# A change to a kernel

A Trainium2 kernel in raw Bass. Each change is traced through the code before it is run; then its result is given, and at the end why.

## The inputs

From the reference program:

~~~python
kernel_name = 'mk_gnn_ffn_d1_gnn_r8_f16b9f'
~~~

The reference program's inputs, by name, type and shape:

~~~text
x: float32 [6250, 256]
src: int32 [100000]
dst: int32 [100000]
edge_weight1: float32 [100000, 1]
L0_gnn_W_src: float32 [256, 256]
L0_gnn_W_dst: float32 [256, 256]
L0_gnn_att_src: float32 [4, 64]
L0_gnn_att_dst: float32 [4, 64]
L0_gnn_bias: float32 [256]
L0_gnn_ln_gamma: float32 [256]
L0_gnn_ln_beta: float32 [256]
L0_gnn_prelu_w: float32 [256]
L0_ffn_Wg: float32 [256, 8]
L0_ffn_bg: float32 [8]
L0_ffn_bias: float32 [8]
L0_ffn_W1: float32 [8, 256, 512]
L0_ffn_b1: float32 [8, 512]
L0_ffn_W2: float32 [8, 512, 256]
L0_ffn_b2: float32 [8, 256]
~~~

## The kernel

This version passes the check below. Parts that the changes do not touch are left out, as marked.

~~~python
import numpy as np
import concourse.bass as bass
from concourse import mybir
from contextlib import ExitStack
F32 = mybir.dt.float32
F32R = mybir.dt.float32r
I32 = mybir.dt.int32
I16 = mybir.dt.int16
BF16 = mybir.dt.bfloat16
ALU = mybir.AluOpType
ACT = mybir.ActivationFunctionType
AX = mybir.AxisListType
P = 128
N, D = 6250, 256
E = 100000
HEADS, HC = 4, 64
NEG_SLOPE, LN_EPS = 0.2, 1e-5
TILES = -(-N // P)
NP_ = TILES * P
PAD_NODE = NP_ - 1
CH = 7
CHUNKS = TILES // CH
ET = 8
SUP = ET * P
NSUP = -(-E // SUP)
EP = NSUP * SUP
ROW = D + HEADS
KD = D // P
NX, HID = 8, 512
KH = HID // P
GT = 4
GROUPS = TILES // GT
PARTS = 3
SLOTS = 4
TINY = 1e-30
assert TILES % CH == 0 and NSUP % SLOTS == 2 and TILES - GROUPS * GT == 1
def hold(engine, semaphore, value, passed):
    engine.wait_ge(semaphore, value)
    engine.sem_inc(passed, 1)
def build_program(nc, x, src_idx, dst_part, dst_row, W_src, W_dst, att_src, att_dst, bias, ln_gamma, ln_beta,
# ... lines 41 to 43 left out
    table = nc.dram_tensor("h_src_table", [NP_, ROW], F32).ap()
    table_tiles = table.rearrange("(t p) c -> p t c", p=P)
    bounds_dram = nc.dram_tensor("bounds_dram", [NSUP, 2], I32).ap()
    dst16 = nc.dram_tensor("dst16", [NSUP, SUP], I16).ap()
    x1_dram = nc.dram_tensor("x1_dram", [NP_, D], F32).ap()
    x1_tiles = x1_dram.rearrange("(t p) d -> p t d", p=P)
    whole = ExitStack()
    with whole:
        def sb(name, shape, dt=F32, ctx=whole):
            return ctx.enter_context(nc.sbuf_tensor(name, shape, dt))
        def ps(name, shape, ctx):
            return ctx.enter_context(nc.psum_tensor(name, shape, F32))
        def sem(name):
            return whole.enter_context(nc.semaphore(name))
# ... lines 58 to 61 left out
        sp_passed, dve_passed, pe_passed, pool_passed = sem("sp_passed"), sem("dve_passed"), sem("pe_passed"), sem("pool_passed")
        acc_ctx = ExitStack()
        with acc_ctx:
            acc = sb("acc", [P, TILES + 1, ROW], F32, acc_ctx)
            edge_ctx = ExitStack()
            node_id = sb("node_id", [P, TILES], F32, edge_ctx)
            col_id = sb("col_id", [P, P], F32, edge_ctx)
            node_parts = sb("node_parts", [P, TILES, PARTS * 2 * HEADS], BF16, edge_ctx)
            block_base = sb("block_base", [P, TILES], F32, edge_ctx)
            dst_f = sb("dst_f", [P, NSUP * ET], F32, edge_ctx)
            with ExitStack() as c:
# ... lines 73 to 93 left out
                lohi = sb("lohi", [NSUP, 2], F32, c)
                lohi_i = sb("lohi_i", [NSUP, 2], I32, c)
                node_id_i = sb("node_id_i", [P, TILES], I32, c)
                col_id_i = sb("col_id_i", [P, P], I32, c)
                ps_T = ps("ps_T", [P, 2, 512], c)
                ps_h = ps("ps_h", [P, 2, 512], c)
                dst_in, rows16_ready, dst16_out = sem("dst_in"), sem("rows16_ready"), sem("dst16_out")
                x_in, w_in, rows_in, table_out = sem("x_in"), sem("w_in"), sem("rows_in"), sem("table_out")
# ... lines 102 to 108 left out
                def _(sp):
                    sp.dma_start(rows[:], dst_row).then_inc(rows_in, 16)
                    sp.dma_start(dst_i[:], dst_part).then_inc(dst_in, 16)
                    with sp.Fori(0, CHUNKS) as g:
                        sp.dma_start(xs[:, bass.ds(g * CH, CH), :], x_tiles[:, bass.ds(g * CH, CH), :]).then_inc(x_in, 16)
                        hold(sp, x_in, g * 16 + 16, sp_passed)
                    sp.wait_ge(rows16_ready, 1)
                    sp.dma_start(dst16, rows16[:]).then_inc(dst16_out, 16)
                    sp.wait_ge(dst16_out, 16)
                    hold(sp, lohi_ready, 1, sp_passed)
                    sp.dma_start(bounds_dram, lohi_i[:]).then_inc(bounds_in, 16)
                    hold(sp, bounds_in, 16, sp_passed)
                    sp.dma_start(bounds[:], bounds_dram[None, :, :]).then_inc(bounds_in, 16)
                    hold(sp, bounds_in, 32, sp_passed)
                    with sp.Fori(0, CHUNKS) as g:
                        hold(sp, h_out, g * CH + CH + 1, sp_passed)
                        sp.dma_start(table_tiles[:, bass.ds(g * CH, CH), :], hs[:, bass.ds(g * CH, CH), :]).then_inc(table_out, 16)
                    hold(sp, table_out, 16 * CHUNKS, sp_passed)
                @block.scalar
                def _(act):
                    act.dma_start(w_aug[:, :, 0:D], W_src.rearrange("(k p) n -> p k n", p=P)).then_inc(w_in, 16)
                    act.dma_start(w_dst[:], W_dst.rearrange("(k p) n -> p k n", p=P)).then_inc(w_in, 16)
                    act.dma_start(att_b[:, 0, :], att_src.partition_broadcast(P)).then_inc(w_in, 16)
                    act.dma_start(att_b[:, 1, :], att_dst.partition_broadcast(P)).then_inc(w_in, 16)
                    act.wait_ge(consts, 1)
                    with act.Fori(0, CHUNKS) as g:
                        act.wait_ge(stats_ready, g + 1)
                        nc.scalar.activation(sd[:], meanvar[:, :, 1], ACT.Sqrt,
                                             bias=eps[:]).then_inc(sd_ready, 1)
                    with act.Fori(0, CHUNKS) as g:
                        act.wait_ge(rstd_ready, g + 1)
                        for j in range(CH):
                            t = g * CH + j
                            act.wait_ge(xT_done, t + 1)
                            nc.scalar.activation(xn[:, j, :], xs[:, bass.ds(t, 1), :], ACT.Identity,
                                                 bias=nmr[:, bass.ds(t, 1)], scale=rstd[:, bass.ds(t, 1)]).then_inc(xn_ready, 1)
                            act.wait_ge(xT_done, t + CH + 1)
                            act.wait_ge(h_done, t + 1)
                            nc.scalar.copy(xnT[:, j, :, :], ps_T[:, j % 2, 0:D]).then_inc(xT_ready, 1)
                @block.gpsimd
                def _(pool):
                    nc.gpsimd.memset(ident[:], 0.0)
                    nc.gpsimd.memset(eps[:], LN_EPS)
                    nc.gpsimd.iota(node_id_i[:], pattern=[[P, TILES]], base=0, channel_multiplier=1)
                    nc.gpsimd.iota(col_id_i[:], pattern=[[1, P]], base=0, channel_multiplier=0)
                    pool.drain()
                    nc.gpsimd.tensor_copy(node_id[:], node_id_i[:])
                    nc.gpsimd.tensor_copy(col_id[:], col_id_i[:])
                    nc.gpsimd.affine_select(out=ident[:], in_=ident[:], compare_op=ALU.not_equal, fill=1.0, base=0,
                                            pattern=[[-1, P]], channel_multiplier=1)
                    pool.drain()
                    nc.gpsimd.memset(gmax_all[:], 0.0).then_inc(consts, 1)
                    nc.gpsimd.memset(acc[:], 0.0)
                    pool.wait_ge(consts, 1)
                    pool.wait_ge(gmax_ready, 1)
                    nc.gpsimd.partition_all_reduce(gmax_all[:], gmax[:], P, bass.bass_isa.ReduceOp.max).then_inc(gmax_done, 1)
                @block.vector
                def _(dve):
                    dve.sem_inc(h_out, 1)
                    dve.wait_ge(w_in, 64)
                    for side, w in ((0, w_aug[:, :, 0:D]), (1, w_dst[:])):
                        nc.vector.tensor_tensor(prod[:], w, att_b[:, side, :].unsqueeze(1).to_broadcast([P, KD, D]), ALU.mult)
                        dve.drain()
                        lo = D + side * HEADS
                        nc.vector.tensor_reduce(w_aug[:, :, lo:lo + HEADS], prod[:].rearrange("p k (h c) -> p k h c", h=HEADS),
                                                AX.X, ALU.add)
                        dve.drain()
                    nc.vector.memset(gmax[:], 0.0).then_inc(w_ready, 1)
# ... lines 177 to 183 left out
                    dve.drain()
                    nc.vector.tensor_scalar(lohi_i[:, 1:2], lohi_i[:, 1:2], 1, None, ALU.add).then_inc(lohi_ready, 1)
                    nc.vector.tensor_copy(rows16[:], rows[:]).then_inc(rows16_ready, 1)
                    dve.wait_ge(dst_in, 16)
                    nc.vector.tensor_copy(dst_f[:], dst_i[:])
                    dve.wait_ge(consts, 1)
                    nc.vector.tensor_scalar(block_base[:], node_id[:], node_id[:, 0:1], None, ALU.subtract)
                    with dve.Fori(0, CHUNKS) as g:
                        dve.wait_ge(x_in, g * 16 + 16)
                        for j in range(CH):
# ... lines 194 to 201 left out
                        nc.vector.scalar_tensor_tensor(out=nmr[:, bass.ds(g * CH, CH)], in0=meanvar[:, :, 0],
                                                       scalar=-1.0, in1=rstd[:, bass.ds(g * CH, CH)], op0=ALU.mult,
                                                       op1=ALU.mult).then_inc(rstd_ready, 1)
                    with dve.Fori(0, CHUNKS) as g:
                        for j in range(CH):
                            t = g * CH + j
                            dve.wait_ge(h_done, t + CH + 1)
                            nc.vector.tensor_copy(hs[:, bass.ds(t, 1), :], ps_h[:, j % 2, 0:ROW])
                            nc.vector.tensor_copy(node_tab[:, bass.ds(t, 1), 0:HEADS],
                                                  ps_h[:, j % 2, ROW:ROW + HEADS]).then_inc(h_out, 1)
                    dve.drain()
                    nc.vector.tensor_reduce(gmax[:], hs[:, :, D:ROW].rearrange("p t h -> p h t"), AX.X, ALU.max).then_inc(gmax_ready, 1)
                    dve.wait_ge(gmax_done, 1)
                    nc.vector.tensor_tensor(shift_z[:], node_tab[:, :, 0:HEADS],
                                            gmax_all[:].unsqueeze(1).to_broadcast([P, TILES, HEADS]), ALU.add)
                    dve.drain()
                    nc.vector.scalar_tensor_tensor(out=node_tab[:, :, HEADS:2 * HEADS], in0=shift_z[:], scalar=NEG_SLOPE,
# ... lines 219 to 227 left out
                    nc.vector.tensor_tensor(part[2], left[:], part[1], ALU.subtract)
                @block.tensor
                def _(pe):
                    pe.sem_inc(xT_done, CH)
                    pe.sem_inc(h_done, CH)
                    pe.wait_ge(consts, 1)
                    pe.wait_ge(w_ready, 1)
                    with pe.Fori(0, CHUNKS) as g:
                        for j in range(CH):
                            t = g * CH + j
                            pe.wait_ge(xn_ready, t + 1)
                            for k in range(KD):
                                i = nc.tensor.transpose(ps_T[:, j % 2, k * P:(k + 1) * P], xn[:, j, k * P:(k + 1) * P], ident[:])
                            i.then_inc(xT_done, 1)
                            pe.wait_ge(xT_ready, t + 1)
                            pe.wait_ge(h_out, t + 1 if j == 0 else t)
                            for k in range(KD):
                                i = nc.tensor.matmul(ps_h[:, j % 2, 0:D + 2 * HEADS], xnT[:, j, k, :], w_aug[:, k, :],
                                                     start=(k == 0), stop=(k == KD - 1))
                            i.then_inc(h_done, 1)
            with edge_ctx:
                with ExitStack() as c:
                    msg = sb("msg", [P, SLOTS, ET, ROW], F32, c)
                    idx = sb("idx", [P, SLOTS, ET], I32, c)
                    row_b = sb("row_b", [P, 2, SUP], I16, c)
                    sel_n = sb("sel_n", [P, 2, SUP // 2], BF16, c)
                    sel_e = sb("sel_e", [P, 2, ET // 2, P], F32, c)
                    edge_tab = sb("edge_tab", [P, ET, 2 * HEADS], F32, c)
                    score = sb("score", [P, 2, ET, HEADS], F32, c)
                    zeros = sb("zeros", [1, PARTS * ET * 2 * HEADS], BF16, c)
                    ps_tab = ps("ps_tab", [P, 2, 512], c)
                    ps_agg = ps("ps_agg", [P, 512], c)
                    idx_in = [sem(f"idx_in{u}") for u in range(SLOTS)]
                    gathered = [sem(f"gathered{u}") for u in range(SLOTS)]
                    row_in = [sem(f"row_in{u}") for u in range(2)]
                    row_used, zeros_ready = sem("row_used"), sem("zeros_ready")
                    seln_ready = [sem(f"seln_ready{h}") for h in range(2)]
                    seln_used = [sem(f"seln_used{h}") for h in range(2)]
                    tab_done, tab_out = sem("tab_done"), sem("tab_out")
                    score_ready, p_ready, msg_ready, msg_used = sem("score_ready"), sem("p_ready"), sem("msg_ready"), sem("msg_used")
                    sele_ready = [sem(f"sele_ready{h}") for h in range(2)]
                    sele_used = [sem(f"sele_used{h}") for h in range(2)]
                    added = sem("added")
                    block = c.enter_context(nc.Block())
                    HALF = ET // 2
                    TURNS = (NSUP - 2) // SLOTS
                    def steps(engine, step):
                        with engine.Fori(0, TURNS) as i:
                            for u in range(SLOTS):
                                step(i * SLOTS + u, u, i, True)
                        for u in range(2):
                            step(TURNS * SLOTS + u, u, TURNS, u == 0)
                    def load_bounds(engine, regs, s):
                        engine.load(regs, bounds[0:1, bass.ds(s, 1), :] if not isinstance(s, int) else bounds[0:1, s, :])
                    def block_range(engine, regs):
                        return engine.snap(regs[0], min_val=0, max_val=TILES - 1), engine.snap(regs[1], min_val=1, max_val=TILES)
                    @block.sync
                    def _(sp):
                        for u in range(SLOTS):
                            sp.dma_start(idx[:, u, :], src_idx[u]).then_inc(idx_in[u], 16)
                        for u in range(2):
                            sp.dma_start(row_b[:, u, :], dst16[u:u + 1, :].partition_broadcast(P)).then_inc(row_in[u], 16)
                        with sp.Fori(0, (NSUP - SLOTS - 2) // SLOTS) as i:
                            for u in range(SLOTS):
                                s = i * SLOTS + u
                                hold(sp, row_used, s + 1, sp_passed)
                                sp.dma_start(row_b[:, u % 2, :], dst16[bass.ds(s + 2, 1), :].partition_broadcast(P)).then_inc(row_in[u % 2], 16)
                                hold(sp, gathered[u], i * (16 * ET) + 16 * ET, sp_passed)
                                sp.dma_start(idx[:, u, :], src_idx[bass.ds(s + SLOTS, 1)].rearrange("a p r -> (a p) r")).then_inc(idx_in[u], 16)
                        for s in range(NSUP - SLOTS - 2, NSUP - 2):
                            sp.wait_ge(row_used, s + 1)
                            sp.dma_start(row_b[:, s % 2, :], dst16[s + 2:s + 3, :].partition_broadcast(P)).then_inc(row_in[s % 2], 16)
                            if s + SLOTS < NSUP:
                                sp.wait_ge(gathered[s % SLOTS], (s // SLOTS + 1) * 16 * ET)
                                sp.dma_start(idx[:, s % SLOTS, :], src_idx[s + SLOTS]).then_inc(idx_in[s % SLOTS], 16)
                    @block.gpsimd
                    def _(pool):
                        def step(s, u, i, more):
                            pool.wait_ge(idx_in[u], i * 16 + 16)
                            hold(pool, msg_used, s + 1, pool_passed)
                            for r in range(ET):
                                nc.gpsimd.indirect_dma_start(
                                    out=msg[:, u, r, :], out_offset=None, in_=table,
                                    in_offset=bass.IndirectOffsetOnAxis(ap=idx[:, u, r:r + 1], axis=0)
                                ).then_inc(gathered[u], 16)
                        steps(pool, step)
                    @block.scalar
                    def _(act):
                        def weigh(s, u):
                            act.wait_ge(score_ready, s + 1)
                            nc.scalar.activation(msg[:, u, :, D:ROW], score[:, u % 2, :, :], ACT.Exp).then_inc(p_ready, 1)
                        def step(s, u, i, more):
                            if more:
                                weigh(s + 1, (u + 1) % SLOTS)
                        weigh(0, 0)
                        steps(act, step)
                    @block.vector
                    def _(dve):
                        nc.vector.memset(zeros[:], 0.0)
                        nc.vector.memset(ps_agg[:], 0.0)
                        dve.drain().then_inc(zeros_ready, 1)
                        npair, epair, b_prev = (dve.alloc_register(n) for n in ("npair", "epair", "b_prev"))
                        now, nxt = ([dve.alloc_register(f"{n}{k}") for k in range(2)] for n in ("now", "next"))
                        dve.reg_mov(npair, 1)
                        dve.reg_mov(epair, 1)
                        dve.reg_mov(b_prev, TILES)
                        def select_nodes(s, u, i, regs):
                            lo, end = block_range(dve, regs)
                            hold(dve, row_in[u % 2], (s // 2 if isinstance(s, int) else i * (SLOTS // 2) + u // 2) * 16 + 16, dve_passed)
                            with dve.Fori(lo, end) as b:
                                n = dve.snap(npair)
                                for h in range(2):
                                    dve.wait_ge(seln_used[h], n)
                                    nc.vector.tensor_scalar(sel_n[:, h, :], row_b[:, u % 2, h * (SUP // 2):(h + 1) * (SUP // 2)],
                                                            node_id[:, bass.ds(b, 1)], None, ALU.is_equal).then_inc(seln_ready[h], 1)
                                dve.reg_add(npair, npair, 1)
                            dve.drain().then_inc(row_used, 1)
                        def scores(s, u, i):
                            sc = score[:, u % 2, :, :]
                            dve.wait_ge(tab_done, s + 1)
                            nc.vector.tensor_reduce(edge_tab[:], ps_tab[:, u % 2, 0:PARTS * ET * 2 * HEADS].rearrange(
                                "p (r k c) -> p r c k", r=ET, k=PARTS), AX.X, ALU.add).then_inc(tab_out, 1)
                            dve.drain()
                            dve.wait_ge(gathered[u], i * (16 * ET) + 16 * ET)
                            nc.vector.tensor_tensor(sc, msg[:, u, :, D:ROW], edge_tab[:, :, 0:HEADS], ALU.add)
                            dve.drain()
                            nc.vector.scalar_tensor_tensor(out=sc, in0=sc, scalar=NEG_SLOPE, in1=sc, op0=ALU.mult, op1=ALU.max)
                            dve.drain()
                            nc.vector.tensor_tensor(sc, sc, edge_tab[:, :, HEADS:2 * HEADS], ALU.subtract).then_inc(score_ready, 1)
                        def add_last():
                            b = dve.snap(b_prev, min_val=0, max_val=TILES)
                            nc.vector.tensor_tensor(acc[:, bass.ds(b, 1), :], acc[:, bass.ds(b, 1), :],
                                                    ps_agg[:, 0:ROW].unsqueeze(1), ALU.add).then_inc(added, 1)
                        def step(s, u, i, more):
                            nu, ni = (u + 1) % SLOTS, i + (u + 1) // SLOTS
                            if more:
                                load_bounds(dve, nxt, s + 1)
                                select_nodes(s + 1, nu, ni, nxt)
                            dve.wait_ge(p_ready, s + 1)
                            h4 = msg[:, u, :, 0:D].rearrange("p r (h c) -> p r h c", h=HEADS)
                            nc.vector.tensor_tensor(h4, h4, msg[:, u, :, D:ROW].unsqueeze(3).to_broadcast([P, ET, HEADS, HC]),
                                                    ALU.mult).then_inc(msg_ready, 1)
                            if more:
                                scores(s + 1, nu, ni)
                            lo, end = block_range(dve, now)
                            with dve.Fori(lo, end) as b:
                                n = dve.snap(epair)
                                for h in range(2):
                                    dve.wait_ge(sele_used[h], n)
                                    if h == 1:
                                        add_last()
                                    dst = dst_f[:, bass.ds(s * ET + h * HALF, HALF)]
                                    nc.vector.scalar_tensor_tensor(
                                        out=sel_e[:, h, :, :], in0=col_id[:].unsqueeze(1).to_broadcast([P, HALF, P]),
                                        scalar=block_base[:, bass.ds(b, 1)], in1=dst.unsqueeze(2).to_broadcast([P, HALF, P]),
                                        op0=ALU.add, op1=ALU.is_equal).then_inc(sele_ready[h], 1)
                                dve.reg_add(epair, epair, 1)
                                dve.reg_mov(b_prev, b)
                            if more:
                                for k in range(2):
                                    dve.reg_mov(now[k], nxt[k])
                        load_bounds(dve, now, 0)
                        select_nodes(0, 0, 0, now)
                        scores(0, 0, 0)
                        steps(dve, step)
                        n = dve.snap(epair)
                        dve.wait_ge(sele_used[1], n)
                        add_last()
                    @block.tensor
                    def _(pe):
                        for h in range(2):
                            pe.sem_inc(seln_used[h], 1)
                            pe.sem_inc(sele_used[h], 1)
                        pe.sem_inc(msg_used, SLOTS)
                        pe.sem_inc(tab_out, 2)
                        pe.wait_ge(zeros_ready, 1)
                        npair, epair = pe.alloc_register("npair"), pe.alloc_register("epair")
                        now, nxt = ([pe.alloc_register(f"{n}{k}") for k in range(2)] for n in ("now", "next"))
                        pe.reg_mov(npair, 1)
                        pe.reg_mov(epair, 1)
                        W = PARTS * 2 * HEADS
                        def tables(s, u, regs):
                            lo, end = block_range(pe, regs)
                            pe.wait_ge(tab_out, s + 1)
                            bank = ps_tab[:, u % 2, 0:ET * W]
                            nc.tensor.matmul(bank, zeros[:, 0:P], zeros[:], start=True, stop=False)
                            with pe.Fori(lo, end) as b:
                                n = pe.snap(npair)
                                for h in range(2):
                                    pe.wait_ge(seln_ready[h], n)
                                    for r in range(HALF):
                                        at = (h * HALF + r) * W
                                        m = nc.tensor.matmul(bank[:, at:at + W], sel_n[:, h, r * P:(r + 1) * P],
                                                             node_parts[:, bass.ds(b, 1), :], start=False, stop=False)
                                    m.then_inc(seln_used[h], 1)
                                pe.reg_add(npair, npair, 1)
                            nc.tensor.matmul(bank, zeros[:, 0:P], zeros[:], start=False, stop=True).then_inc(tab_done, 1)
                        def step(s, u, i, more):
                            if more:
                                load_bounds(pe, nxt, s + 1)
                                tables(s + 1, (u + 1) % SLOTS, nxt)
                            hold(pe, msg_ready, s + 1, pe_passed)
                            lo, end = block_range(pe, now)
                            with pe.Fori(lo, end) as b:
                                n = pe.snap(epair)
                                for h in range(2):
                                    pe.wait_ge(sele_ready[h], n)
                                    if h == 0:
                                        pe.wait_ge(added, n)
                                    for r in range(HALF):
                                        m = nc.tensor.matmul(ps_agg[:, 0:ROW], sel_e[:, h, r, :], msg[:, u, h * HALF + r, :],
                                                             start=(h + r == 0), stop=(h * HALF + r == ET - 1))
                                    m.then_inc(sele_used[h], 1)
                                pe.reg_add(epair, epair, 1)
                            pe.drain().then_inc(msg_used, 1)
                            if more:
                                for k in range(2):
                                    pe.reg_mov(now[k], nxt[k])
                        load_bounds(pe, now, 0)
                        tables(0, 0, now)
                        steps(pe, step)
                with ExitStack() as c:
                    xr = sb("xr", [P, CH, D], F32, c)
                    o = sb("o", [P, CH, D], F32, c)
                    pos = sb("pos", [P, CH, D], F32, c)
                    x1 = sb("x1", [P, CH, D], F32, c)
                    rden = sb("rden", [P, TILES, HEADS], F32, c)
                    vec = sb("vec", [P, 4, D], F32, c)
                    stats = sb("stats4", [P, CH, 6], F32, c)
                    meanvar = sb("meanvar4", [P, CH, 2], F32, c)
                    sd = sb("sd4", [P, CH], F32, c)
                    rstd = sb("rstd4", [P, CH], F32, c)
                    nmr = sb("nmr4", [P, CH], F32, c)
                    vec_in, xr_in, x1_stored = sem("vec_in"), sem("xr_in"), sem("x1_stored")
                    stats_ready, sd_ready, rstd_ready = sem("stats4_ready"), sem("sd4_ready"), sem("rstd4_ready")
                    norm_ready, y_ready, pos_ready, x1_ready, x_added = sem("norm4_ready"), sem("y4_ready"), sem("pos4_ready"), sem("x1_ready"), sem("x4_added")
                    block = c.enter_context(nc.Block())
                    def row(k):
                        return vec[:, k, :].unsqueeze(1).to_broadcast([P, CH, D])
                    @block.sync
                    def _(sp):
                        for k, v in enumerate((bias, ln_gamma, ln_beta, prelu_w)):
                            sp.dma_start(vec[:, k, :], v.partition_broadcast(P)).then_inc(vec_in, 16)
                        with sp.Fori(0, CHUNKS) as g:
                            hold(sp, x1_ready, g + 1, sp_passed)
                            sp.dma_start(xr[:], x_tiles[:, bass.ds(g * CH, CH), :]).then_inc(xr_in, 16)
                            hold(sp, x1_ready, g + 2, sp_passed)
                            sp.dma_start(x1_tiles[:, bass.ds(g * CH, CH), :], x1[:]).then_inc(x1_stored, 16)
                            hold(sp, x1_stored, 16 * g + 32, sp_passed)
                    @block.gpsimd
                    def _(pool):
                        with pool.Fori(0, CHUNKS) as g:
                            pool.wait_ge(xr_in, 16 * g + 16)
                            pool.wait_ge(pos_ready, g + 1)
                            nc.gpsimd.tensor_tensor(xr[:], xr[:], pos[:], ALU.add).then_inc(x_added, 1)
                    @block.scalar
                    def _(act):
                        with act.Fori(0, CHUNKS) as g:
                            act.wait_ge(stats_ready, g + 1)
                            nc.scalar.activation(sd[:], meanvar[:, :, 1], ACT.Sqrt, bias=eps[:]).then_inc(sd_ready, 1)
                            act.wait_ge(rstd_ready, g + 1)
                            for j in range(CH):
                                i = nc.scalar.activation(o[:, j, :], o[:, j, :], ACT.Identity, bias=nmr[:, j:j + 1], scale=rstd[:, j:j + 1])
                            i.then_inc(norm_ready, 1)
                            act.wait_ge(y_ready, g + 1)
                            nc.scalar.activation(pos[:], o[:], ACT.Relu).then_inc(pos_ready, 1)
                    @block.vector
                    def _(dve):
                        dve.sem_inc(x1_ready, 1)
                        dve.sem_inc(x1_stored, 16)
                        nc.vector.tensor_scalar(rden[:], acc[:, 0:TILES, D:ROW], TINY, None, ALU.max)
                        dve.drain()
                        nc.vector.reciprocal(rden[:], rden[:])
                        dve.drain()
                        dve.wait_ge(vec_in, 64)
                        with dve.Fori(0, CHUNKS) as g:
                            dve.drain()
                            nc.vector.tensor_tensor(o[:].rearrange("p t (h c) -> p t h c", h=HEADS),
                                                    acc[:, bass.ds(g * CH, CH), 0:D].rearrange("p t (h c) -> p t h c", h=HEADS),
                                                    rden[:, bass.ds(g * CH, CH), :].unsqueeze(3).to_broadcast([P, CH, HEADS, HC]), ALU.mult)
                            dve.drain()
                            nc.vector.tensor_tensor(o[:], o[:], row(0), ALU.add)
                            dve.drain()
                            for j in range(CH):
                                nc.vector.bn_stats(stats[:, j, :], o[:, j, :])
                            dve.drain()
                            for j in range(CH):
                                i = nc.vector.bn_aggr(meanvar[:, j, :], stats[:, j, :])
                            i.then_inc(stats_ready, 1)
                            dve.wait_ge(sd_ready, g + 1)
                            nc.vector.reciprocal(rstd[:], sd[:])
                            dve.drain()
                            nc.vector.scalar_tensor_tensor(out=nmr[:], in0=meanvar[:, :, 0], scalar=-1.0, in1=rstd[:],
                                                           op0=ALU.mult, op1=ALU.mult).then_inc(rstd_ready, 1)
                            dve.wait_ge(norm_ready, g + 1)
                            nc.vector.tensor_tensor(o[:], o[:], row(1), ALU.mult)
                            dve.drain()
                            nc.vector.tensor_tensor(o[:], o[:], row(2), ALU.add).then_inc(y_ready, 1)
                            dve.wait_ge(pos_ready, g + 1)
                            nc.vector.scalar_tensor_tensor(out=o[:], in0=o[:], scalar=0.0, in1=row(3), op0=ALU.min, op1=ALU.mult)
                            dve.drain()
                            dve.wait_ge(x_added, g + 1)
                            dve.wait_ge(x1_stored, 16 * g + 16)
                            nc.vector.tensor_tensor(x1[:], xr[:], o[:], ALU.add).then_inc(x1_ready, 1)
        with ExitStack() as c:
            w1h = sb("w1h", [P, NX, KD, HID], F32R, c)
# ... lines 534 to 566 left out
            combT = sb("combT", [NX, GT, P], F32, c)
            ps_h = ps("ps_h5", [P, KH, 512], c)
            ps_y = ps("ps_y5", [P, GT, 512], c)
            small_in, raw_in, raw_used = sem("small_in"), [sem("raw_in0"), sem("raw_in1")], sem("raw_used")
            ramp_ready, b1T_done, b1T_ready, weights_ready = sem("ramp_ready"), sem("b1T_done"), sem("b1T_ready"), sem("weights_ready")
# ... lines 572 to 579 left out
            HU = NX * KH
            block = c.enter_context(nc.Block())
            def groups(engine, body):
                with engine.Fori(0, GROUPS) as g:
                    body(g, g * GT, GT, (g % 2) * GT, g * (NX * GT))
                body(GROUPS, GROUPS * GT, 1, (GROUPS % 2) * GT, GROUPS * NX * GT)
            @block.sync
            def _(sp):
                sp.dma_start(wg[:], Wg.rearrange("(k p) n -> p k n", p=P)).then_inc(small_in, 16)
                sp.dma_start(gate_b[:, 0, :], bg.partition_broadcast(P)).then_inc(small_in, 16)
                sp.dma_start(gate_b[:, 1, :], gbias.partition_broadcast(P)).then_inc(small_in, 16)
                sp.dma_start(b1_rows[:], b1.rearrange("e (k p) -> (e k) p", p=P)).then_inc(small_in, 16)
                sp.dma_start(b2_sb[:], b2).then_inc(small_in, 16)
                for g in range(2):
                    sp.dma_start(y[:, g * GT:(g + 1) * GT, :], x1_tiles[:, g * GT:(g + 1) * GT, :]).then_inc(x1_in, 16)
                    hold(sp, x1_in, 16 * g + 16, sp_passed)
                with sp.Fori(0, NX) as e:
                    hold(sp, raw_used, 2 * e + 1, sp_passed)
                    sp.dma_start(raw[:, 0, :].rearrange("p (k n) -> p k n", k=KD),
                                 W1[bass.ds(e, 1)].rearrange("a (k p) n -> p (a k) n", p=P)).then_inc(raw_in[0], 16)
                    hold(sp, raw_used, 2 * e + 2, sp_passed)
                    sp.dma_start(raw[:, 1, :].rearrange("p (k n) -> p k n", k=KH),
                                 W2[bass.ds(e, 1)].rearrange("a (k p) n -> p (a k) n", p=P)).then_inc(raw_in[1], 16)
                def store(g, slot, tile, tiles):
                    sp.dma_start(out_tiles[:, bass.ds(tile, tiles), :] if not isinstance(tile, int) else out_tiles[:, tile:tile + tiles, :],
                                 y[:, bass.ds(slot, tiles), :] if not isinstance(slot, int) else y[:, slot:slot + tiles, :]
                                 ).then_inc(y_out, 16)
                    hold(sp, y_out, 16 * g + 16, sp_passed)
                with sp.Fori(0, GROUPS - 2) as g:
                    hold(sp, y_added, g * (NX * GT) + NX * GT, sp_passed)
                    store(g, (g % 2) * GT, g * GT, GT)
                    sp.dma_start(y[:, bass.ds((g % 2) * GT, GT), :], x1_tiles[:, bass.ds(g * GT + 2 * GT, GT), :]).then_inc(x1_in, 16)
                for g in (GROUPS - 2, GROUPS - 1):
                    hold(sp, y_added, (g + 1) * NX * GT, sp_passed)
                    store(g, (g % 2) * GT, g * GT, GT)
                    if g == GROUPS - 2:
                        slot = (GROUPS % 2) * GT
                        sp.dma_start(y[:, slot:slot + 1, :], x1_tiles[:, GROUPS * GT:TILES, :]).then_inc(x1_in, 16)
                hold(sp, y_added, GROUPS * NX * GT + NX, sp_passed)
                store(GROUPS, (GROUPS % 2) * GT, GROUPS * GT, 1)
            @block.gpsimd
            def _(pool):
                nc.gpsimd.iota(ramp_i[:], pattern=[[0, GT], [1, NX]], base=-NX, channel_multiplier=0)
                pool.drain()
                nc.gpsimd.tensor_copy(ramp[:], ramp_i[:]).then_inc(ramp_ready, 1)
            @block.scalar
            def _(act):
                act.wait_ge(b1T_done, 1)
                nc.scalar.copy(b1T[:], ps_y[:, 0, 0:NX * KH]).then_inc(b1T_ready, 1)
                def body(g, tile, tiles, slot, ybase):
                    cols = tiles * P
                    act.wait_ge(stats_ready, g + 1)
                    nc.scalar.activation(sd[:, 0:tiles], meanvar[:, 0:tiles, 1], ACT.Sqrt, bias=eps[:]).then_inc(sd_ready, 1)
                    act.wait_ge(rstd_ready, g + 1)
                    for j in range(tiles):
                        i = nc.scalar.activation(xn[:, j, :], y[:, bass.ds(slot + j, 1), :] if not isinstance(slot, int) else y[:, slot + j, :],
                                                 ACT.Identity, bias=nmr[:, j:j + 1], scale=rstd[:, j:j + 1])
                    i.then_inc(xn_ready, 1)
                    act.wait_ge(xT_done, g + 1)
                    for k in range(KD):
                        nc.scalar.copy(xTh[:, k, 0:cols], ps_h[:, k, 0:cols]).then_inc(xh_ready, 1)
                    act.wait_ge(gap_ready, g + 1)
                    nc.scalar.activation(wts[:, 1, 0:tiles], gap[:, 0:tiles], ACT.Exp).then_inc(e_ready, 1)
                    act.wait_ge(combT_done, g + 1)
                    nc.scalar.copy(combT[:, 0:tiles, :], ps_h[0:NX, 3, 0:cols]).then_inc(combT_ready, 1)
                    for n in range(HU):
                        act.wait_ge(h_done, g * HU + n + 1)
                        act.wait_ge(hT_ready, g * HU + n + 1)
                        nc.scalar.activation(h32[:, n % KH, 0:cols], ps_h[:, n % KH, 0:cols], ACT.Relu,
                                             bias=b1T[:, n:n + 1]).then_inc(h_out, 1)
                groups(act, body)
            @block.vector
            def _(dve):
# ... lines 653 to 668 left out
                def body(g, tile, tiles, slot, ybase):
                    cols = tiles * P
                    def yt(j):
                        return y[:, slot + j, :] if isinstance(slot, int) else y[:, bass.ds(slot + j, 1), :].rearrange("p a d -> p (a d)")
# ... lines 673 to 691 left out
                    def wide(v):
                        return v.unsqueeze(2).to_broadcast([P, tiles, NX])
# ... lines 694 to 723 left out
                    dve.drain()
                    nc.vector.tensor_tensor(comb[:, 0:tiles, :], pick[:, 0, 0:tiles, :], pick[:, 1, 0:tiles, :], ALU.add).then_inc(comb_ready, 1)
                    for j in range(tiles):
                        if j == 0:
# ... lines 728 to 731 left out
                    def split(e):
                        for k in range(KH):
                            n = e * KH + k
                            dve.wait_ge(h_out, g * HU + n + 1)
                            if k < KH - 1:
                                dve.wait_ge(w2_done, g * (NX * (KH - 1)) + e * (KH - 1) + k + 1)
                            else:
                                dve.wait_ge(y_done, ybase + e * tiles + 1)
                            nc.vector.tensor_copy(hh[:, k, 0:cols], h32[:, k, 0:cols])
                            dve.drain()
                            nc.vector.tensor_tensor(hl[:, k, 0:cols], h32[:, k, 0:cols], hh[:, k, 0:cols].bitcast(F32),
                                                    ALU.subtract).then_inc(hT_ready, 1)
                    split(0)
                    for e in range(NX):
                        if e + 1 < NX:
                            split(e + 1)
                        for j in range(tiles):
                            dve.wait_ge(y_done, ybase + e * tiles + j + 2)
                            nc.vector.scalar_tensor_tensor(out=yt(j), in0=ps_y[:, j, 0:D], scalar=comb[:, j, e:e + 1], in1=yt(j),
                                                           op0=ALU.mult, op1=ALU.add).then_inc(y_added, 1)
                groups(dve, body)
            @block.tensor
            def _(pe):
                pe.sem_inc(w2_done, KH - 1)
                pe.sem_inc(y_done, 1)
                pe.wait_ge(small_in, 80)
                nc.tensor.transpose(ps_y[:, 0, 0:NX * KH], b1_rows[:], ident[0:NX * KH, 0:NX * KH]).then_inc(b1T_done, 1)
                pe.wait_ge(b1T_ready, 1)
                pe.wait_ge(weights_ready, 1)
                def three(out_, ah, al, bh, bl, start, stop):
                    nc.tensor.matmul(out_, ah, bh, start=start, stop=False)
                    nc.tensor.matmul(out_, ah, bl, start=False, stop=False)
                    return nc.tensor.matmul(out_, al, bh, start=False, stop=stop)
# ... lines 765 to 786 left out
                    def first_layer(e):
                        for m in range(KH):
                            n = e * KH + m
                            if e > 0:
                                pe.wait_ge(h_out, g * HU + n - KH + 1)
                            for k in range(KD):
                                i = three(ps_h[:, m, 0:cols], w1h[:, e, k, m * P:(m + 1) * P], w1l[:, e, k, m * P:(m + 1) * P],
                                          xTh[:, k, 0:cols], xTl[:, k, 0:cols], k == 0, k == KD - 1)
                            i.then_inc(h_done, 1)
# ... lines 796 to 816 left out
def kernel(**inputs):
# ... lines 818 to 824 left out
    dst = np.full(EP, PAD_NODE, np.int32)
# ... lines 826 to 840 left out
    args = [nc.dram_tensor(k, v.shape, mybir.dt.from_np(v.dtype), kind="ExternalInput").ap() for k, v in arrays.items()]
    args.append(nc.dram_tensor("out_x", (NP_, D), F32, kind="ExternalOutput").ap())
# ... lines 843 to 846 left out
~~~

## The check

Each version is built for the chip and then run in the instruction-level simulator with its race detector on. The run must end, and the outputs must be finite and agree with the reference within bounds. A version can fail by a data race, a semaphore race, a deadlock, NaN or inf, wrong values, a read of memory that it has not written, or a refusal by the build. The simulator fills memory that was never written with NaN and refuses most reads of bytes that still belong to an earlier tile.

## Change 1, to the kernel above

~~~diff
--- before.py
+++ after.py
@@ -250,24 +250,22 @@
                     msg = sb("msg", [P, SLOTS, ET, ROW], F32, c)
                     idx = sb("idx", [P, SLOTS, ET], I32, c)
                     row_b = sb("row_b", [P, 2, SUP], I16, c)
-                    sel_n = sb("sel_n", [P, 2, SUP // 2], BF16, c)
-                    sel_e = sb("sel_e", [P, 2, ET // 2, P], F32, c)
+                    sel_n = sb("sel_n", [P, 2, 2, SUP // 2], BF16, c)
+                    sel_e = sb("sel_e", [P, 2, 2, ET // 2, P], F32, c)
                     edge_tab = sb("edge_tab", [P, ET, 2 * HEADS], F32, c)
                     score = sb("score", [P, 2, ET, HEADS], F32, c)
                     zeros = sb("zeros", [1, PARTS * ET * 2 * HEADS], BF16, c)
                     ps_tab = ps("ps_tab", [P, 2, 512], c)
-                    ps_agg = ps("ps_agg", [P, 512], c)
+                    ps_agg = ps("ps_agg", [P, 2, 512], c)
                     idx_in = [sem(f"idx_in{u}") for u in range(SLOTS)]
                     gathered = [sem(f"gathered{u}") for u in range(SLOTS)]
                     row_in = [sem(f"row_in{u}") for u in range(2)]
                     row_used, zeros_ready = sem("row_used"), sem("zeros_ready")
                     seln_ready = [sem(f"seln_ready{h}") for h in range(2)]
-                    seln_used = [sem(f"seln_used{h}") for h in range(2)]
                     tab_done, tab_out = sem("tab_done"), sem("tab_out")
                     score_ready, p_ready, msg_ready, msg_used = sem("score_ready"), sem("p_ready"), sem("msg_ready"), sem("msg_used")
                     sele_ready = [sem(f"sele_ready{h}") for h in range(2)]
-                    sele_used = [sem(f"sele_used{h}") for h in range(2)]
-                    added = sem("added")
+                    seln_used, agg_done = sem("seln_used"), sem("agg_done")
                     block = c.enter_context(nc.Block())
                     HALF = ET // 2
                     TURNS = (NSUP - 2) // SLOTS
@@ -323,24 +321,28 @@
                         steps(act, step)
                     @block.vector
                     def _(dve):
+                        dve.sem_inc(msg_used, SLOTS - 1)
                         nc.vector.memset(zeros[:], 0.0)
                         nc.vector.memset(ps_agg[:], 0.0)
                         dve.drain().then_inc(zeros_ready, 1)
                         npair, epair, b_prev = (dve.alloc_register(n) for n in ("npair", "epair", "b_prev"))
                         now, nxt = ([dve.alloc_register(f"{n}{k}") for k in range(2)] for n in ("now", "next"))
-                        dve.reg_mov(npair, 1)
-                        dve.reg_mov(epair, 1)
+                        dve.reg_mov(npair, 0)
+                        dve.reg_mov(epair, 0)
                         dve.reg_mov(b_prev, TILES)
                         def select_nodes(s, u, i, regs):
                             lo, end = block_range(dve, regs)
-                            hold(dve, row_in[u % 2], (s // 2 if isinstance(s, int) else i * (SLOTS // 2) + u // 2) * 16 + 16, dve_passed)
-                            with dve.Fori(lo, end) as b:
-                                n = dve.snap(npair)
+                            def select(b):
                                 for h in range(2):
-                                    dve.wait_ge(seln_used[h], n)
-                                    nc.vector.tensor_scalar(sel_n[:, h, :], row_b[:, u % 2, h * (SUP // 2):(h + 1) * (SUP // 2)],
+                                    nc.vector.tensor_scalar(sel_n[:, u % 2, h, :], row_b[:, u % 2, h * (SUP // 2):(h + 1) * (SUP // 2)],
                                                             node_id[:, bass.ds(b, 1)], None, ALU.is_equal).then_inc(seln_ready[h], 1)
                                 dve.reg_add(npair, npair, 1)
+                            hold(dve, row_in[u % 2], (s // 2 if isinstance(s, int) else i * (SLOTS // 2) + u // 2) * 16 + 16, dve_passed)
+                            select(lo)
+                            with dve.If(end > lo + 1):
+                                with dve.Fori(lo + 1, end) as b:
+                                    hold(dve, seln_used, dve.snap(npair), dve_passed)
+                                    select(b)
                             dve.drain().then_inc(row_used, 1)
                         def scores(s, u, i):
                             sc = score[:, u % 2, :, :]
@@ -354,10 +356,11 @@
                             nc.vector.scalar_tensor_tensor(out=sc, in0=sc, scalar=NEG_SLOPE, in1=sc, op0=ALU.mult, op1=ALU.max)
                             dve.drain()
                             nc.vector.tensor_tensor(sc, sc, edge_tab[:, :, HEADS:2 * HEADS], ALU.subtract).then_inc(score_ready, 1)
-                        def add_last():
+                        def add_last(bank):
+                            dve.wait_ge(agg_done, dve.snap(epair) + 1)
                             b = dve.snap(b_prev, min_val=0, max_val=TILES)
-                            nc.vector.tensor_tensor(acc[:, bass.ds(b, 1), :], acc[:, bass.ds(b, 1), :],
-                                                    ps_agg[:, 0:ROW].unsqueeze(1), ALU.add).then_inc(added, 1)
+                            return nc.vector.tensor_tensor(acc[:, bass.ds(b, 1), :], acc[:, bass.ds(b, 1), :],
+                                                           ps_agg[:, bank, 0:ROW].unsqueeze(1), ALU.add)
                         def step(s, u, i, more):
                             nu, ni = (u + 1) % SLOTS, i + (u + 1) // SLOTS
                             if more:
@@ -367,44 +370,42 @@
                             h4 = msg[:, u, :, 0:D].rearrange("p r (h c) -> p r h c", h=HEADS)
                             nc.vector.tensor_tensor(h4, h4, msg[:, u, :, D:ROW].unsqueeze(3).to_broadcast([P, ET, HEADS, HC]),
                                                     ALU.mult).then_inc(msg_ready, 1)
+                            def select(b):
+                                for h in range(2):
+                                    dst = dst_f[:, bass.ds(s * ET + h * HALF, HALF)]
+                                    nc.vector.scalar_tensor_tensor(
+                                        out=sel_e[:, u % 2, h, :, :], in0=col_id[:].unsqueeze(1).to_broadcast([P, HALF, P]),
+                                        scalar=block_base[:, bass.ds(b, 1)], in1=dst.unsqueeze(2).to_broadcast([P, HALF, P]),
+                                        op0=ALU.add, op1=ALU.is_equal).then_inc(sele_ready[h], 1)
+                            lo, end = block_range(dve, now)
+                            select(lo)
+                            add_last((u + 1) % 2).then_inc(msg_used, 1)
+                            dve.reg_add(epair, epair, 1)
+                            dve.reg_mov(b_prev, lo)
+                            with dve.If(end > lo + 1):
+                                with dve.Fori(lo + 1, end) as b:
+                                    add_last(u % 2)
+                                    select(b)
+                                    dve.reg_add(epair, epair, 1)
+                                    dve.reg_mov(b_prev, b)
                             if more:
                                 scores(s + 1, nu, ni)
-                            lo, end = block_range(dve, now)
-                            with dve.Fori(lo, end) as b:
-                                n = dve.snap(epair)
-                                for h in range(2):
-                                    dve.wait_ge(sele_used[h], n)
-                                    if h == 1:
-                                        add_last()
-                                    dst = dst_f[:, bass.ds(s * ET + h * HALF, HALF)]
-                                    nc.vector.scalar_tensor_tensor(
-                                        out=sel_e[:, h, :, :], in0=col_id[:].unsqueeze(1).to_broadcast([P, HALF, P]),
-                                        scalar=block_base[:, bass.ds(b, 1)], in1=dst.unsqueeze(2).to_broadcast([P, HALF, P]),
-                                        op0=ALU.add, op1=ALU.is_equal).then_inc(sele_ready[h], 1)
-                                dve.reg_add(epair, epair, 1)
-                                dve.reg_mov(b_prev, b)
-                            if more:
                                 for k in range(2):
                                     dve.reg_mov(now[k], nxt[k])
                         load_bounds(dve, now, 0)
                         select_nodes(0, 0, 0, now)
                         scores(0, 0, 0)
                         steps(dve, step)
-                        n = dve.snap(epair)
-                        dve.wait_ge(sele_used[1], n)
-                        add_last()
+                        add_last((NSUP - 1) % 2)
                     @block.tensor
                     def _(pe):
-                        for h in range(2):
-                            pe.sem_inc(seln_used[h], 1)
-                            pe.sem_inc(sele_used[h], 1)
-                        pe.sem_inc(msg_used, SLOTS)
+                        pe.sem_inc(agg_done, 1)
                         pe.sem_inc(tab_out, 2)
                         pe.wait_ge(zeros_ready, 1)
                         npair, epair = pe.alloc_register("npair"), pe.alloc_register("epair")
                         now, nxt = ([pe.alloc_register(f"{n}{k}") for k in range(2)] for n in ("now", "next"))
-                        pe.reg_mov(npair, 1)
-                        pe.reg_mov(epair, 1)
+                        pe.reg_mov(npair, 0)
+                        pe.reg_mov(epair, 0)
                         W = PARTS * 2 * HEADS
                         def tables(s, u, regs):
                             lo, end = block_range(pe, regs)
@@ -412,15 +413,15 @@
                             bank = ps_tab[:, u % 2, 0:ET * W]
                             nc.tensor.matmul(bank, zeros[:, 0:P], zeros[:], start=True, stop=False)
                             with pe.Fori(lo, end) as b:
+                                pe.reg_add(npair, npair, 1)
                                 n = pe.snap(npair)
                                 for h in range(2):
                                     pe.wait_ge(seln_ready[h], n)
                                     for r in range(HALF):
                                         at = (h * HALF + r) * W
-                                        m = nc.tensor.matmul(bank[:, at:at + W], sel_n[:, h, r * P:(r + 1) * P],
+                                        m = nc.tensor.matmul(bank[:, at:at + W], sel_n[:, u % 2, h, r * P:(r + 1) * P],
                                                              node_parts[:, bass.ds(b, 1), :], start=False, stop=False)
-                                    m.then_inc(seln_used[h], 1)
-                                pe.reg_add(npair, npair, 1)
+                                m.then_inc(seln_used, 1)
                             nc.tensor.matmul(bank, zeros[:, 0:P], zeros[:], start=False, stop=True).then_inc(tab_done, 1)
                         def step(s, u, i, more):
                             if more:
@@ -429,17 +430,14 @@
                             hold(pe, msg_ready, s + 1, pe_passed)
                             lo, end = block_range(pe, now)
                             with pe.Fori(lo, end) as b:
+                                pe.reg_add(epair, epair, 1)
                                 n = pe.snap(epair)
                                 for h in range(2):
                                     pe.wait_ge(sele_ready[h], n)
-                                    if h == 0:
-                                        pe.wait_ge(added, n)
                                     for r in range(HALF):
-                                        m = nc.tensor.matmul(ps_agg[:, 0:ROW], sel_e[:, h, r, :], msg[:, u, h * HALF + r, :],
+                                        m = nc.tensor.matmul(ps_agg[:, u % 2, 0:ROW], sel_e[:, u % 2, h, r, :], msg[:, u, h * HALF + r, :],
                                                              start=(h + r == 0), stop=(h * HALF + r == ET - 1))
-                                    m.then_inc(sele_used[h], 1)
-                                pe.reg_add(epair, epair, 1)
-                            pe.drain().then_inc(msg_used, 1)
+                                m.then_inc(agg_done, 1)
                             if more:
                                 for k in range(2):
                                     pe.reg_mov(now[k], nxt[k])
~~~

### Trace

1. The hunks in order.
   - `sel_n` and `sel_e` gain a leading parity dimension, and `ps_agg` becomes two banks.
   - `seln_used[h]`, `sele_used[h]` and `added` go. Single `seln_used` and `agg_done` come.
   - DVE issues `sem_inc(msg_used, SLOTS - 1)`, and `npair`/`epair` start at 0.
   - `select_nodes` peels its first block without a wait. The others sit in `If`/`Fori` behind `seln_used`.
   - `add_last(bank)` waits `agg_done >= epair + 1` and no longer increments `added`.
   - In `step`, `select(lo)` comes before `add_last((u + 1) % 2)`, which increments `msg_used`. The remaining blocks run `add_last(u % 2)` then `select(b)`. `scores(s+1)` moves behind them.
   - The closing add uses bank `(NSUP - 1) % 2`.
   - PE pre-increments `agg_done` by 1, raises its counters at loop start, signals once per block, and drops its `added` wait and its drain with `msg_used`.

2. Space. `sel_e` grows to 2*2*4*128*4 = 16384 bytes per partition, up by 8192. `sel_n` grows to 2*2*512*2 = 4096, up by 2048. Beside `acc` at 50*260*4 = 52000 and `msg` at 4*8*260*4 = 33280 there is ample room. PSUM holds `ps_tab` in 2 banks and `ps_agg` in 2 of the 8. Each matmul output is 260 fp32 in one bank, so placement closes.

3. Can the unwaited first node selection overwrite `sel_n` under PE? In step s it writes parity (s+1)%2, last read by `tables(s-1)`. `scores(s)`, issued earlier, waited `tab_done >= s+1`, and PE signals that after `tables(s)`. For extra blocks, `npair` is 1 after the first `select` at s=0. The hold needs `seln_used >= 1`, which PE gives after both halves of block 1. The overwrite is therefore ordered.

4. PE counts. At the first trip PE sets `npair` = 1 and waits both `seln_ready` at 1. DVE raised each once. The same holds for `epair` and `sele_ready`. `agg_done` is 1 from the start and 2 after block 1. DVE's first `add_last(1)` waits for 1 and adds zeroed bank 1 into scratch block `TILES`. `epair` becomes 1, so the next add waits for 2. The values match.

5. Does any reader meet a new name before its write? `nc.vector.memset(ps_agg[:], 0.0)` covers both banks before `zeros_ready`, and `acc` is zeroed in full, block `TILES` included. `seln_used` and `agg_done` are created before the block. No unwritten read appears.

6. `msg` slots. Gather k waits `msg_used >= k+1`. Three initial credits admit k = 0, 1, 2. Step s raises the count to s+4, admitting k = s+3 in slot (s-1)%4. The add carrying that increment waited until every matmul of chunk s-1 had finished, since `epair` counts all its blocks. At s=0 slot 3 is fresh, and at s=1 slot 0 is released after chunk 0. The last gather, k=97, is admitted by step 94. Slot reuse closes.

7. PSUM reuse. Step s reads bank (s-1)%2 after `select(lo)`, while PE may write bank s%2, so these are different banks. PE reaches bank (s-1)%2 again in step s+1, behind `sele_ready` from selections issued after that read. Within a chunk, `add_last(u % 2)` reads block b's predecessor before `select(b)` raises `sele_ready`. The Trainium skill's PSUM page calls the VectorE queue strict FIFO, and the unchanged pair of copies ending in `.then_inc(h_out, 1)` leans on the later instruction's increment in the same manner. No bank conflict is seen.

8. `sel_e` parity. `select(lo)` at step s overwrites chunk s-2's matrix. The first add of step s-1 waited for all blocks up to chunk s-2. Later blocks wait for their own predecessor. This closes on `dve.wait_ge(agg_done, dve.snap(epair) + 1)`.

9. Is there a circular wait? DVE in `select_nodes(s+1)` may need PE in `tables(s+1)`. PE arrives there after chunk s-1, all of whose selections DVE issued in step s-1. `tab_out >= s+2` is supplied by `scores(s-1)`. DVE's extra adds in step s need PE on chunk s, with `msg_ready` already raised before them. `scores(s+1)` needs gather s+1, admitted earlier. No cycle is visible.

10. Which order protected `acc` before? The old block issued h=0 selection, `add_last`, then h=1 selection with `sele_ready[1]`. The next add waited `sele_used[1]`, which PE could raise only after that h=1 selection. This ordered successive read-modify-writes of one `acc` block through PE. That chain is removed with `sele_used` and must be replaced.

11. Does the new chain cover the first add of a step? The issued sequence is `select(lo)` h=0, `select(lo)` h=1, `add_last(prev bank)`, then, for a second block, `add_last(u % 2)`. The second add waits `agg_done`, which depends on `sele_ready` of `select(lo)`, issued BEFORE the first add. PE neither waits on `msg_used` nor on any signal from the first add. No drain sits between them. That `agg_done` value can be reached while the first add is still unfinished.

12. Do the two adds touch the same bytes? `acc[:, b_prev]` uses the last block of chunk s-1, then `reg_mov(b_prev, lo)` selects the first block of chunk s. The ranges follow destination order, with 100000 edges over 6250 nodes giving about 2048 per 128-node block against 1024 per chunk. When chunk s-1 ends in block 5 and chunk s spans 5 and 6, add one writes `acc[:, 5, :]` and add two immediately reads it. Range-building lines are partly left out, but consecutive chunks sharing a block is what this size makes usual.

13. Single-block middle steps: the next step's add has `select_nodes` and `scores` drains in between, so they are ordered. Loop trip to loop trip is ordered by `select(b)` and `agg_done`, and the blocks differ. At the tail, step 97 has `more` false. It issues `select(lo)`, `add_last(0)` into `b_prev`, and with one block goes straight to `add_last(1)`. Block 48 begins near edge 98304, where chunk 96 begins, and the padding node 6271 is also in block 48. Both adds then target `acc[:, 48, :]`, again with no completion wait or drain.

14. Could VectorE order close this by itself? The Trainium skill's VectorE page says that its automatic pipeline DRAIN does not make a same-engine read-after-write safe; a tail of a freshly written tile was measured stale without a semaphore. The kernel's explicit `dve.drain()` calls between dependent operations fit that. A register move or a branch adds no completion wait. The dependency stays open.

15. Weighing: waits, slots, banks and space hold. The fault is the unordered read-after-write, and write-after-write, on `acc` between the first add of a step and the following add. It arises at the first two-block chunk whose first block equals its predecessor's last, early in the run, and again likely at the tail. Values may even come out right in the simulator, but the detector should report the pair first. The forecast is a data race.

Verdict before the run: it fails with a data race (chance of passing: 13 in 100).

### Result

The version failed with a data race.

~~~text
RaceCondition: Single-core race (core 0)
READ(acc) without proper synchronization with prior op WRITE(acc) which is DVE instruction #386, but this READ is only synchronized with DVE instructions through #385.
Prior Instruction I-1422 : DVE TensorTensor out=[dt.float32@acc_set:R[DVE_tmp_1427][[13000, 128], [1, 260]]] in=[dt.float32@acc_set:R[DVE_tmp_1427][[13000, 128], [1, 260]], dt.float32@ps_agg_set+512:[[1024, 128], [1, 260]]] op=AluOpType.add  update:S[msg_used]++1
Current Instruction I-1447 : DVE TensorTensor out=[dt.float32@acc_set:R[DVE_tmp_1452][[13000, 128], [1, 260]]] in=[dt.float32@acc_set:R[DVE_tmp_1452][[13000, 128], [1, 260]], dt.float32@ps_agg_set:[[1024, 128], [1, 260]]] op=AluOpType.add 
~~~

## Trying a fix

Steps 11 and 12 found it: I-1422, the add that raises `msg_used`, is DVE #386; I-1447 reads `acc` synchronized only through #385. Every add must wait for earlier DVE writes; a drain in `add_last` also covers step 13's tail.

~~~diff
--- before.py
+++ after.py
@@ -358,4 +358,5 @@
                             nc.vector.tensor_tensor(sc, sc, edge_tab[:, :, HEADS:2 * HEADS], ALU.subtract).then_inc(score_ready, 1)
                         def add_last(bank):
+                            dve.drain()
                             dve.wait_ge(agg_done, dve.snap(epair) + 1)
                             b = dve.snap(b_prev, min_val=0, max_val=TILES)
~~~

The drain completes the preceding add before the next one reads `acc`, both inside the extra-block loop and at the closing call. It waits only for DVE work already issued, so it adds no circular wait, and no semaphore count or space changes. The remaining risk is a fault hidden behind the first report; the recounted `agg_done`, `msg_used` and bank orders show none, so a pass is likely. Chance of passing: 86 in 100.

The patched version passed the check.

The patched version passed, though it was not run on a chip. The drain cures the fault, but adds order that is not needed. "Every add must wait for earlier DVE writes" asks too much, since only a pending write of the same `acc` block matters. The step's first add follows drains, and later loop trips follow `agg_done`. A step's first add now also waits for `select(lo)`, whose result it does not read. The closing call's drain was not tested alone.

## Why change 1 failed

The Trainium skill's VectorE page decides the case: issue order does not make a dependent read safe after a write on the same engine, so the write's completion has to be awaited. Before the change, `.then_inc(added, 1)` fed `pe.wait_ge(added, n)`, and the next add waited for the `sele_used[1]` that PE raised after that. Completion therefore came back to VectorE through PE.

A chip can be harmed: that page reports stale columns between consecutive dependent VectorE operations. The wait for PE may hide this by delay but guarantees nothing.

The trace in hindsight. The forecast was right. Step 11 decided it, and step 14 holds.

Step 2 is false in "2*2*4*128*4 = 16384 bytes per partition, up by 8192": the product is 8192, up by 4096. Its "Each matmul output is 260 fp32" fits `ps_agg` only: the outputs in `ps_tab` are 24 or 192 columns wide, which also fit one bank.

Step 12 rested on left-out range lines and an even spread of edges, and so does the closing pair of step 13. The message shows the pair inside a step, because the closing add reads bank 1. The patched version differs from the failing one by one drain in `add_last`, so its pass bears out the cause in the simulator.

To carry over. When a handshake such as `added` is removed around a read-modify-write on VectorE, check that the next update of the same bytes waits for something that follows the previous update's completion; a PE count fed by selections issued before that update does not.
